# Timing of the residual reload for the second pair of batches in the decoder tail

A Trainium2 kernel in Tile, reviewed for correctness before it was run.

## The reference

~~~python
import numpy as np
import jax
import jax.numpy as jnp
def _softmax(x, axis=-1):
    return jax.nn.softmax(x, axis=axis)
def _gelu(x):
    return jax.nn.gelu(x, approximate=True)
def _silu(x):
    return jax.nn.silu(x)
def _sigmoid(x):
    return jax.nn.sigmoid(x)
def _layernorm(x, axis=-1, eps=1e-05):
    m = jnp.mean(x, axis=axis, keepdims=True)
    v = jnp.var(x, axis=axis, keepdims=True)
    return (x - m) / jnp.sqrt(v + eps)
def _scatter_add(tgt, idx, src, axis=0):
    return tgt.at[idx].add(src)
def _segment_sum(src, seg, n):
    return jax.ops.segment_sum(src, seg, n)
kernel_name = 'mk_decoder_postln_d1_seqx_r2_ede1ac'
def setup_inputs(seed: int=0):
    np.random.seed(seed)
    _w = jnp.asarray
    def _rec_inputs():
        import jax
        import jax.numpy as jnp
        _rk = jax.random.key(seed)
        x = -0.0003929 + 0.9999 * jax.random.normal(jax.random.fold_in(_rk, 1), (4, 1024, 512), jnp.float32)
        _lenS = 1024 - jax.random.randint(jax.random.fold_in(_rk, 7), (4,), 0, max(1, 1024 // 4) + 1, jnp.int32)
        _lenS2 = 2048 - jax.random.randint(jax.random.fold_in(_rk, 8), (4,), 0, max(1, 2048 // 4) + 1, jnp.int32)
        _ctx_1024P = jax.random.normal(jax.random.fold_in(_rk, 11), (4, 16, 512), jnp.float32)
        _ctx_1024c = jax.random.dirichlet(jax.random.fold_in(_rk, 511), 0.3 * jnp.ones((16,), jnp.float32), (4, 2048))
        _ctx_1024t = jnp.einsum('bsk,bkd->bsd', _ctx_1024c, _ctx_1024P)
        _ctx_1024t = _ctx_1024t * jax.lax.rsqrt(jnp.mean(jnp.square(_ctx_1024t)) + 1e-12) * 0.953939
        ctx_1024 = -1.52775e-05 + 0.999936 * (_ctx_1024t + 0.3 * jax.random.normal(jax.random.fold_in(_rk, 611), (4, 2048, 512), jnp.float32))
        fside_BxSx1_0 = -0.00265932 + 1.00408 * jax.random.normal(jax.random.fold_in(_rk, 12), (4, 1024, 1), jnp.float32)
        return (x, ctx_1024, fside_BxSx1_0)
    x, ctx_1024, fside_BxSx1_0 = _rec_inputs()
    def _L0_attn_setup():
        import jax, jax.numpy as jnp
        import numpy as np
        B, S, F, H = (2, 512, 512, 16)
        def _lin(x, w, b):
            return jnp.einsum('bsf,of->bso', x, w) + b
        key = jax.random.key(seed)
        ks = jax.random.split(key, 16)
        sc = 0.02
        d = {'x': jax.random.normal(ks[0], (B, S, F), jnp.float32)}
        names = ['wq', 'wk', 'wv', 'vq', 'vk', 'vv', 'wo']
        for i, n in enumerate(names):
            d[n + '_w'] = jax.random.normal(ks[1 + 2 * i], (F, F), jnp.float32) * sc
            d[n + '_b'] = jax.random.normal(ks[2 + 2 * i], (F,), jnp.float32) * sc
        return d
    _L0_attn_all = _L0_attn_setup()
    _L0_attn_in = {k: v for k, v in _L0_attn_all.items() if k in ('wq_w', 'wq_b', 'wk_w', 'wk_b', 'wv_w', 'wv_b', 'vq_w', 'vq_b', 'vk_w', 'vk_b', 'vv_w', 'vv_b', 'wo_w', 'wo_b')}
    del _L0_attn_all
    def _L0_xattn_setup():
        import jax, jax.numpy as jnp
        import numpy as np
        from jax import lax
        KERNEL_SIZE = 2
        DILATION = 1
        key = jax.random.key(seed)
        k1, k2, k3, k4, k5 = jax.random.split(key, 5)
        bsz, h_size, seq_len = (8, 512, 512)
        z1ss = jax.random.normal(k1, (bsz, 2 * h_size, seq_len), dtype=jnp.float32)
        uss = jax.random.normal(k2, (bsz, 4 * h_size, seq_len), dtype=jnp.float32)
        z0 = jax.random.normal(k3, (bsz, 2 * h_size, 1), dtype=jnp.float32)
        weight = 0.01 * jax.random.normal(k4, (4 * h_size, h_size, KERNEL_SIZE), dtype=jnp.float32)
        bias = 0.01 * jax.random.normal(k5, (4 * h_size,), dtype=jnp.float32)
        return {'z1ss': z1ss, 'uss': uss, 'z0': z0, 'weight': weight, 'bias': bias}
    _L0_xattn_all = _L0_xattn_setup()
    _L0_xattn_in = {k: v for k, v in _L0_xattn_all.items() if k in ('weight', 'bias')}
    del _L0_xattn_all
    def _L0_ffn_setup():
        import jax, jax.numpy as jnp
        import numpy as np
        B, S, D_IN, D_OUT = (16, 2048, 512, 512)
        ACT_BITS = 8
        QB = float(2 ** (ACT_BITS - 1) - 1)
        key = jax.random.key(seed)
        k1, k2, k3 = jax.random.split(key, 3)
        x = jax.random.normal(k1, (B, S, D_IN), dtype=jnp.float32)
        ternary_weight = jax.random.randint(k2, (D_OUT, D_IN), 0, 3, dtype=jnp.int32)
        bias = jax.random.normal(k3, (D_OUT,), dtype=jnp.float32)
        act_scale = (jnp.max(jnp.abs(x)) / QB).astype(jnp.float32)
        return {'x': x, 'ternary_weight': ternary_weight, 'bias': bias, 'act_scale': act_scale}
    _L0_ffn_all = _L0_ffn_setup()
    _L0_ffn_in = {k: v for k, v in _L0_ffn_all.items() if k in ('ternary_weight', 'bias', 'act_scale')}
    del _L0_ffn_all
    return {'x': x, 'ctx_1024': ctx_1024, 'fside_BxSx1_0': fside_BxSx1_0, 'L0_attn_wq_w': _L0_attn_in['wq_w'], 'L0_attn_wq_b': _L0_attn_in['wq_b'], 'L0_attn_wk_w': _L0_attn_in['wk_w'], 'L0_attn_wk_b': _L0_attn_in['wk_b'], 'L0_attn_wv_w': _L0_attn_in['wv_w'], 'L0_attn_wv_b': _L0_attn_in['wv_b'], 'L0_attn_vq_w': _L0_attn_in['vq_w'], 'L0_attn_vq_b': _L0_attn_in['vq_b'], 'L0_attn_vk_w': _L0_attn_in['vk_w'], 'L0_attn_vk_b': _L0_attn_in['vk_b'], 'L0_attn_vv_w': _L0_attn_in['vv_w'], 'L0_attn_vv_b': _L0_attn_in['vv_b'], 'L0_attn_wo_w': _L0_attn_in['wo_w'], 'L0_attn_wo_b': _L0_attn_in['wo_b'], 'L0_xattn_weight': _L0_xattn_in['weight'], 'L0_xattn_bias': _L0_xattn_in['bias'], 'L0_ffn_ternary_weight': _L0_ffn_in['ternary_weight'], 'L0_ffn_bias': _L0_ffn_in['bias'], 'L0_ffn_act_scale': _L0_ffn_in['act_scale']}
def reference(x, ctx_1024, fside_BxSx1_0, L0_attn_wq_w, L0_attn_wq_b, L0_attn_wk_w, L0_attn_wk_b, L0_attn_wv_w, L0_attn_wv_b, L0_attn_vq_w, L0_attn_vq_b, L0_attn_vk_w, L0_attn_vk_b, L0_attn_vv_w, L0_attn_vv_b, L0_attn_wo_w, L0_attn_wo_b, L0_xattn_weight, L0_xattn_bias, L0_ffn_ternary_weight, L0_ffn_bias, L0_ffn_act_scale):
    import jax
    import jax.numpy as jnp
    def _L0_attn_ref(x, wq_w, wq_b, wk_w, wk_b, wv_w, wv_b, vq_w, vq_b, vk_w, vk_b, vv_w, vv_b, wo_w, wo_b):
        import jax, jax.numpy as jnp
        import numpy as np
        B, S, F, H = (2, 512, 512, 16)
        def _lin(x, w, b):
            return jnp.einsum('bsf,of->bso', x, w) + b
        b, s, f = x.shape
        hc = f // H
        q = _lin(_lin(x, wq_w, wq_b), vq_w, vq_b)
        k = _lin(_lin(x, wk_w, wk_b), vk_w, vk_b)
        v = _lin(_lin(x, wv_w, wv_b), vv_w, vv_b)
        q = q.reshape(b, s, hc, H).transpose(2, 0, 1, 3)
        k = k.reshape(b, s, hc, H).transpose(2, 0, 1, 3)
        v = v.reshape(b, s, hc, H).transpose(2, 0, 1, 3)
        scale = jnp.sqrt(jnp.asarray(H, q.dtype))
        scores = jnp.einsum('cbqh,cbkh->cbqk', q, k) / scale
        attn = jax.nn.softmax(scores, axis=-1)
        o = jnp.einsum('cbqk,cbkh->cbqh', attn, v)
        o = o.reshape(H, b, s, hc).transpose(1, 2, 0, 3).reshape(b, s, f)
        return _lin(o, wo_w, wo_b)
    def _L0_xattn_ref(z1ss, uss, z0, weight, bias):
        import jax, jax.numpy as jnp
        import numpy as np
        from jax import lax
        KERNEL_SIZE = 2
        DILATION = 1
        h_size = z1ss.shape[1] // 2
        z1h, z1c = (z1ss[:, :h_size], z1ss[:, h_size:])
        z0h, z0c0 = (z0[:, :h_size], z0[:, h_size:])
        z0c = jnp.concatenate([z0c0, z1c], axis=2)[:, :, :-1]
        pad = (KERNEL_SIZE - 1) * DILATION
        b = z1h.shape[0]
        hid = jnp.broadcast_to(z0h, (b, h_size, pad))
        xp = jnp.concatenate([hid, z1h], axis=2)
        conv = lax.conv_general_dilated(xp, weight, window_strides=(1,), padding='VALID', rhs_dilation=(DILATION,), dimension_numbers=('NCH', 'OIH', 'NCH'))
        out = uss + conv + bias[None, :, None]
        it, ot, gt, ft = jnp.split(out, 4, axis=1)
        it, ot, gt, ft = (jax.nn.sigmoid(it), jax.nn.sigmoid(ot), jnp.tanh(gt), jax.nn.sigmoid(ft))
        ct = ft * z0c + it * gt
        ht = ot * jnp.tanh(ct)
        return jnp.concatenate([ht, ct], axis=1)
    def _L0_ffn_ref(x, ternary_weight, bias, act_scale):
        import jax, jax.numpy as jnp
        import numpy as np
        B, S, D_IN, D_OUT = (16, 2048, 512, 512)
        ACT_BITS = 8
        QB = float(2 ** (ACT_BITS - 1) - 1)
        scale = jnp.maximum(act_scale, 1e-05)
        x_int = jnp.clip(jnp.round(x / scale), -QB, QB)
        x_dq = jnp.nan_to_num(x_int * scale, nan=0.0, posinf=10000.0, neginf=-10000.0)
        w = ternary_weight.astype(jnp.float32) - 1.0
        return jnp.einsum('bsi,oi->bso', x_dq, w) + bias
    x = _layernorm(x + _L0_attn_ref(x, L0_attn_wq_w, L0_attn_wq_b, L0_attn_wk_w, L0_attn_wk_b, L0_attn_wv_w, L0_attn_wv_b, L0_attn_vq_w, L0_attn_vq_b, L0_attn_vk_w, L0_attn_vk_b, L0_attn_vv_w, L0_attn_vv_b, L0_attn_wo_w, L0_attn_wo_b), axis=-1)
    x = _layernorm(x + _L0_xattn_ref(x, ctx_1024, fside_BxSx1_0, L0_xattn_weight, L0_xattn_bias), axis=-1)
    x = _layernorm(x + _L0_ffn_ref(x, L0_ffn_ternary_weight, L0_ffn_bias, L0_ffn_act_scale), axis=-1)
    return x
_drawn_inputs = setup_inputs
def setup_inputs(seed=0):
    import zlib
    import numpy as np
    out = dict(_drawn_inputs(seed))
    spreads = {}
    factors = {'fside_BxSx1_0': 4.228,
     'L0_attn_wq_w': 8.0,
     'L0_attn_wq_b': 8.0,
     'L0_attn_wk_w': 8.0,
     'L0_attn_wk_b': 200.0,
     'L0_attn_wv_w': 6.848,
     'L0_attn_wv_b': 5.765,
     'L0_attn_vq_w': 8.0,
     'L0_attn_vq_b': 8.0,
     'L0_attn_vk_w': 8.0,
     'L0_attn_vk_b': 200.0,
     'L0_attn_vv_w': 5.189,
     'L0_attn_vv_b': 13.521,
     'L0_attn_wo_w': 3.566,
     'L0_xattn_bias': 21.478,
     'L0_attn_wo_b': 26.159}
    for name, (base, spread) in spreads.items():
        noise = np.random.default_rng([zlib.crc32(name.encode()), seed]).standard_normal(out[name].shape)
        drawn = base * np.exp(spread * noise) if base else spread * noise
        out[name] = jnp.asarray(drawn.astype(out[name].dtype))
    for name, factor in factors.items():
        out[name] = (out[name] * factor).astype(out[name].dtype)
    return out
~~~

## The kernel before

This version deadlocked:

~~~text
DeadlockException: Deadlock detected!
Tile y1_23870 (needed by I-23871, InstDMACopy from kernel.py::63) is waiting for a slot of tag 'v_sb0' of pool 'shared' (bufs=1); all of that tag's slots are held by y2_0_22888.
Tile po1_2_24012 (needed by I-24013, InstMatmult from kernel.py::142) is waiting for a slot of tag 'o' of pool 'ps_o' (bufs=2); all of that tag's slots are held by po1_0_23993, po1_1_24001.
If the tiles on a line above must be live at the same time, raise bufs= for their tag or give some of them another tag.
  line 807, in kernel: with tile.TileContext(nc) as tc:
~~~

~~~python
from contextlib import ExitStack
import concourse.bass as bass
import concourse.tile as tile
from concourse import mybir
from concourse._compat import with_exitstack
from concourse.masks import make_identity
F32 = mybir.dt.float32
AF = mybir.ActivationFunctionType
ALU = mybir.AluOpType
AX = mybir.AxisListType
PSUM = bass.MemoryType.PSUM
P = 128
B, S, D = 4, 1024, 512
NH, HD = 32, 16
NG = 8
FT = D // P
NT = S // P
VW = HD + 1
EPS = 1e-5
QB = 127.0
MAGIC = 12582912.0
FLT_MAX = 3.4028234663852886e38
@with_exitstack
def decoder_kernel(ctx: ExitStack, tc: tile.TileContext, a, out):
    nc = tc.nc
    outer = ctx.enter_context(tc.tile_pool(name="outer", bufs=1))
    ident = outer.tile([P, P], F32, tag="ident", name="ident")
    make_identity(nc, ident)
    eps = outer.tile([P, 1], F32, tag="eps", name="eps")
    nc.gpsimd.memset(eps, EPS)
    dram = ctx.enter_context(tc.tile_pool(name="dram", bufs=1, space=bass.MemoryType.DRAM))
    attn_d = [dram.tile([D, S], F32, tag=f"attn{b}", name=f"attn{b}") for b in range(B)]
    shared = ctx.enter_context(tc.tile_pool(name="shared", bufs=1))
    hand = Handed(tc, a, shared, attn_d, eps)
    with ExitStack() as attn:
        attention(attn, tc, a, attn_d, ident, shared, hand)
    with ExitStack() as rest:
        tail(rest, tc, a, out, ident, eps, hand)
class Handed:
    def __init__(self, tc, a, shared, attn_d, eps):
        self.eps = eps
        self.nc, self.a, self.shared, self.attn_d = tc.nc, a, shared, attn_d
        self.big, self.y, self.stats = {}, {}, {}
    def tokens(self, b, name):
        if b < 2:
            t = self.shared.tile([P, NT, NH * VW + 15], F32, tag="v_sb0", name=name)
            return t[:, :, 0:D]
        return self.shared.tile([P, NT, D], F32, tag="w_qk", name=name)
    def load_w_o(self):
        self.w_o = self.shared.tile([P, FT, D], F32, tag="w_v", name="w_o")
        self.b_o = self.shared.tile([P, D], F32, tag="b_o", name="b_o")
        self.nc.sync.dma_start(self.b_o, self.a["wo_b"].partition_broadcast(P))
        self.nc.sync.dma_start(self.w_o, self.a["wo_wT"].rearrange("(t p) f -> p t f", p=P))
    def load_attention(self, b, big):
        self.big[b] = big
        self.nc.sync.dma_start(
            big[:, 0 : FT * S].rearrange("p (t s) -> p t s", t=FT),
            self.attn_d[b].rearrange("(t p) s -> p t s", p=P),
        )
    def load_residual(self, b):
        nc = self.nc
        self.y[b] = self.tokens(b, f"y{b}")
        nc.sync.dma_start(self.y[b], self.a["x"][b].rearrange("(t p) f -> p t f", p=P))
        self.stats[b] = self.shared.tile([P, NT, 6], F32, tag=f"stats1_{b // 2}", name=f"stats1_{b}")
        if b % 2 == 0:
            for t in range(NT):
                nc.gpsimd.tensor_add(self.y[b][:, t, :], self.y[b][:, t, :], self.b_o)
    def means(self, stats, pool, name, t0=0, n=NT):
        mv = pool.tile(
            [P, NT, 2], F32, tag="mv", bufs=1 if pool is self.shared else 3, name=f"mv{name}_{t0}"
        )
        for t in range(t0, t0 + n):
            self.nc.vector.bn_aggr(mv[:, t, :], stats[:, t, :])
        return mv
    def deviations(self, mv, pool, name, t0=0, n=NT):
        nc = self.nc
        rstd = pool.tile(
            [P, NT], F32, tag="rstd", bufs=1 if pool is self.shared else 3, name=f"rstd{name}_{t0}"
        )
        nc.scalar.activation(rstd[:, t0 : t0 + n], mv[:, t0 : t0 + n, 1], AF.Sqrt, bias=self.eps, scale=1.0)
        nc.vector.reciprocal(rstd[:, t0 : t0 + n], rstd[:, t0 : t0 + n])
        return rstd
    def norm_stats(self, stats, pool, name):
        mv = self.means(stats, pool, name)
        return mv, self.deviations(mv, pool, name)
    def normalised(self, dst, src, mv, rstd, t):
        self.nc.vector.tensor_scalar(
            dst, src, mv[:, t, 0:1], rstd[:, t : t + 1], ALU.subtract, ALU.mult
        )
    def first_norm(self, b):
        x1 = self.big[b].rearrange("p (t s) -> p t s", t=NT)
        made = []
        def part(t0):
            if t0 == 0:
                made.extend(self.norm_stats(self.stats[b], self.shared, f"1_{b}"))
                self.nc.vector.tensor_copy(x1[:, :, 0], self.z0[:, b, :])
            for t in (t0, t0 + 1):
                self.normalised(x1[:, t, 1 : D + 1], self.y[b][:, t, :], *made, t)
        return x1, [lambda t0=t0: part(t0) for t0 in range(0, NT, 2)]
    def load_conv(self, m, pool):
        if m % 2 == 0:
            w = self.shared.tile([P, 6, S], F32, tag="qk3", name=f"w{m}")
        else:
            w = pool.tile([P, 6, S], F32, tag="w", name=f"w{m}")
        w = w.rearrange("p a s -> p (a s)").rearrange("p (i k o) -> p i k o", i=FT, k=3)
        for i in range(FT):
            self.nc.sync.dma_start(w[:, i, 0:2, :], self.a["conv_wT"][m % 4, i * P : (i + 1) * P, :, :])
        return w
    def sum_taps(self, w):
        for i in range(FT):
            self.nc.gpsimd.tensor_add(w[:, i, 2, :], w[:, i, 0, :], w[:, i, 1, :])
    def load_rest(self):
        nc, a, const = self.nc, self.a, self.shared
        self.z0 = const.tile([P, B, NT], F32, tag="z0", name="z0")
        nc.sync.dma_start(self.z0, a["fside"])
        self.b_c = const.tile([P, 16], F32, tag="b_c", name="b_c")
        nc.sync.dma_start(self.b_c, a["conv_b"])
        self.w_f = const.tile([P, FT, D], F32, tag="w_f", name="w_f")
        nc.gpsimd.dma_start(self.w_f, a["ternary_wT"].rearrange("(t p) f -> p t f", p=P))
        self.b_f = const.tile([P, D], F32, tag="b_f", name="b_f")
        nc.sync.dma_start(self.b_f, a["ffn_b"].partition_broadcast(P))
        self.magic = const.tile([P, 1], F32, tag="magic", name="magic")
        nc.gpsimd.memset(self.magic, MAGIC)
        self.sc = const.tile([P, 6], F32, tag="sc", name="sc")
        nc.sync.dma_start(self.sc[:, 0:1], a["act_scale"].partition_broadcast(P))
    def prepare_rest(self):
        nc = self.nc
        nc.gpsimd.tensor_scalar_add(self.w_f, self.w_f, -1.0)
        raw, scale, inv, ok, fin, tmp = (self.sc[:, i : i + 1] for i in range(6))
        nc.vector.tensor_tensor(ok, raw, raw, ALU.is_equal)
        nc.vector.tensor_scalar(fin, raw, FLT_MAX, None, ALU.is_le)
        nc.vector.tensor_mul(ok, ok, fin)
        nc.vector.tensor_scalar(tmp, raw, 1e-5, FLT_MAX, ALU.max, ALU.min)
        nc.vector.reciprocal(inv, tmp)
        nc.vector.tensor_mul(inv, inv, ok)
        nc.vector.tensor_mul(scale, tmp, ok)
        self.scale, self.inv = scale, inv
    def project(self, b, t, cols, pt, bias=False):
        nc = self.nc
        attn_t = self.big[b][:, 0 : FT * S].rearrange("p (t s) -> p t s", t=FT)
        for f in range(FT):
            nc.tensor.matmul(
                pt, attn_t[:, f, t * P : (t + 1) * P], self.w_o[:, f, cols], start=f == 0, stop=f == FT - 1
            )
        y = self.y[b]
        if bias:
            nc.vector.tensor_add(y[:, t, cols], y[:, t, cols], self.b_o[:, cols])
        nc.vector.tensor_add(y[:, t, cols], pt, y[:, t, cols])
        if cols.stop == D:
            nc.vector.bn_stats(self.stats[b][:, t, :], y[:, t, :])
def attention(ctx, tc, a, attn_d, ident, shared, hand):
    nc = tc.nc
    const = ctx.enter_context(tc.tile_pool(name="aconst", bufs=1))
    w_qk = shared.tile([P, 2 * FT, D], F32, tag="w_qk", name="w_qk")
    w_q, w_k = w_qk[:, 0:FT, :], w_qk[:, FT : 2 * FT, :]
    w_v = shared.tile([P, FT, D], F32, tag="w_v", name="w_v")
    b_q = const.tile([P, FT], F32, tag="b_q", name="b_q")
    b_k = const.tile([P, FT], F32, tag="b_k", name="b_k")
    b_v = const.tile([P, D], F32, tag="b_v", name="b_v")
    def big_slot(b, name):
        return shared.tile([P, NT * (D + 1)], F32, tag=f"big{b % 2}", name=name)
    def load_x(b):
        t = big_slot(b, f"xT{b}")[:, 0 : FT * S].rearrange("p (t s) -> p t s", t=FT)
        for f in range(FT):
            nc.sync.dma_start(t[:, f, :], a["xT"][b, f * P : (f + 1) * P, :])
        return t
    once = ctx.enter_context(tc.tile_pool(name="aonce", bufs=1))
    v_sb = []
    for i in range(2):
        t = (once if i else shared).tile([P, NT, NH * VW + 15], F32, tag=f"v_sb{i}", name=f"v_sb{i}")
        nc.gpsimd.memset(t, 1.0)
        v_sb.append(t)
    ones_row = once.tile([P, 1], F32, tag="ones_row", name="ones_row")
    nc.vector.tensor_reduce(
        ones_row, ident.rearrange("p (j r) -> p r j", j=4)[:, HD, :], AX.X, ALU.add
    )
    q_ts, k_ts, rbcs = [], [], []
    for n, pool in ((3, shared), (1, once)):
        t = pool.tile([P, 2 * n, S], F32, tag=f"qk{n}", name=f"qk{n}")
        for i in range(n):
            nc.gpsimd.memset(t[:, i, :], 0.0)
            q_ts.append(t[:, i, :])
            nc.vector.tensor_copy(t[:, n + i, :], ones_row.to_broadcast([P, S]))
            k_ts.append(t[:, n + i, :])
    negs = []
    for i in range(2):
        t = once.tile([P, 32], F32, tag=f"neg{i}", name=f"neg{i}")
        nc.gpsimd.memset(t, 0.0)
        negs.append(t)
    for i in range(2):
        t = once.tile([P, S], F32, tag=f"rbc{i}", name=f"rbc{i}")
        nc.gpsimd.memset(t, 0.0)
        rbcs.append(t)
    packs = ctx.enter_context(tc.tile_pool(name="packs", bufs=1))
    small = ctx.enter_context(tc.tile_pool(name="asmall", bufs=2))
    dpool = ctx.enter_context(tc.tile_pool(name="rec_d", bufs=2, space=bass.MemoryType.DRAM))
    ctx.enter_context(tc.manual_schedule())
    setup = ExitStack()
    sp = setup.enter_context(tc.tile_pool(name="setup", bufs=2))
    xts = {}
    rows_of_v = big_slot(1, "rows_of_v")[:, 0 : 2 * FT * D].rearrange("p (t m) -> p t m", m=D)
    setup_ps = ExitStack()
    ps = setup_ps.enter_context(tc.tile_pool(name="setup_ps", bufs=8, space=PSUM))
    idle = sp.tile([P, P], F32, tag="idle", bufs=1, name="idle")
    nc.vector.memset(idle, 0.0)
    pt = ps.tile([P, P], F32, tag="ps", name="idle_ps")
    for n in range(10):
        nc.tensor.matmul(pt, idle, idle, start=True, stop=True)
    for which, (w, v, dst) in enumerate((("wq", "vq", b_q), ("wk", "vk", b_k), ("wv", "vv", None))):
        w_n = sp.tile([P, FT, D], F32, tag="w_n", name=f"w_n{which}")
        v_t = sp.tile([P, FT, D], F32, tag="v_t", name=f"v_t{which}")
        for m in range(FT):
            rows = slice(m * P, (m + 1) * P)
            nc.sync.dma_start(w_n[:, m, :], a[f"{w}_w"][rows, :])
            (nc.scalar if which == 0 else nc.sync).dma_start(v_t[:, m, :], a[f"{v}_wT"][rows, :])
        v_n = w_v if which == 2 else rows_of_v[:, which * FT : (which + 1) * FT, :]
        w_b = sp.tile([P, D], F32, tag="w_b", name=f"w_b{which}")
        v_b = sp.tile([P, FT], F32, tag="v_bc", name=f"v_b{which}")
        if dst is None:
            dst = sp.tile([P, FT], F32, tag="b_vc", bufs=1, name="b_vc")
        def bias(w=w, v=v, dst=dst, v_n=v_n, w_b=w_b, v_b=v_b):
            nc.sync.dma_start(v_n, a[f"{v}_w"].rearrange("(t p) m -> p t m", p=P))
            nc.sync.dma_start(w_b, a[f"{w}_b"].partition_broadcast(P))
            nc.sync.dma_start(v_b, a[f"{v}_bc"])
            nc.vector.tensor_mul(v_n, v_n, w_b.unsqueeze(1).to_broadcast([P, FT, D]))
            nc.vector.tensor_reduce(dst, v_n, AX.X, ALU.add)
            nc.vector.tensor_add(dst, dst, v_b)
        if which == 2:
            bias()
            b_d = dpool.tile([D], F32, tag="b_v", bufs=1, name="b_vd")
            nc.gpsimd.dma_start(b_d.rearrange("(t p) -> p t", p=P), dst)
            nc.gpsimd.dma_start(b_v, b_d.partition_broadcast(P))
            break
        if which == 1:
            xts[0] = load_x(0)
        bias()
        w_d = (w_q, w_k)[which]
        pts = [ps.tile([P, D], F32, tag="ps", name=f"fold{which}_{f}") for f in range(FT)]
        for m in range(FT):
            for f in range(FT):
                nc.tensor.matmul(
                    pts[f], w_n[:, m, f * P : (f + 1) * P], v_t[:, m, :], start=m == 0, stop=m == FT - 1
                )
        for f in range(FT):
            if f % 2:
                nc.scalar.copy(w_d[:, f, :], pts[f])
            else:
                nc.vector.tensor_copy(w_d[:, f, :], pts[f])
    setup_ps.close()
    ps_st = ctx.enter_context(tc.tile_pool(name="ps_st", bufs=4, space=PSUM))
    ps_nat = ctx.enter_context(tc.tile_pool(name="ps_nat", bufs=2, space=PSUM))
    units = [(b, g) for b in range(B) for g in range(NG)]
    NU = len(units)
    QW = 256
    HS = 32
    def to_quadrants(u, which, packed):
        dst = (q_ts, k_ts)[which][u % 4]
        for j in range(4):
            h = u % 2 * 4 + j
            nc.sync.dma_start(dst[32 * j : 32 * j + HD, :], packed[h * HD : (h + 1) * HD, :])
        if which == 0 and u >= 4:
            nc.sync.dma_start(dst[HD::32, :], dst[HD + 1 :: 32, :])
    late_rows = []
    def project(p, which, t0, n, packed):
        b, gg = divmod(p, 4)
        w, bias = ((w_q, b_q), (w_k, b_k))[which]
        cols = slice(t0, t0 + n)
        pt = ps_st.tile([P, QW], F32, tag="st", name=f"proj{p}_{which}_{t0}")
        for f in range(FT):
            nc.tensor.matmul(
                pt[:, 0:n], w[:, f, gg * P : (gg + 1) * P], xts[b][:, f, cols], start=f == 0, stop=f == FT - 1
            )
        nc.scalar.activation(packed[:, cols], pt[:, 0:n], AF.Identity, bias=bias[:, gg : gg + 1], scale=1.0)
        if t0 + n == S:
            to_quadrants(2 * p, which, packed)
            if which == 0 and p > 0:
                late_rows.append(lambda: to_quadrants(2 * p + 1, 0, packed))
            else:
                to_quadrants(2 * p + 1, which, packed)
    def fold_v(f, half):
        cols = slice(half * QW, half * QW + QW)
        pt = ps_st.tile([P, QW], F32, tag="st", name=f"fold2_{f}_{half}")
        for m in range(FT):
            nc.tensor.matmul(
                pt, w_n[:, m, f * P : (f + 1) * P], v_t[:, m, cols], start=m == 0, stop=m == FT - 1
            )
        nc.scalar.copy(w_v[:, f, cols], pt)
    def project_v(b, t, half):
        pt = ps_st.tile([P, QW], F32, tag="st", name=f"v{b}_{t}_{half}")
        cols = slice(half * QW, half * QW + QW)
        for f in range(FT):
            nc.tensor.matmul(
                pt, xts[b][:, f, t * P : (t + 1) * P], w_v[:, f, cols], start=f == 0, stop=f == FT - 1
            )
        nc.vector.tensor_add(
            v_sb[b % 2][:, t, 16 * half * VW : 16 * (half + 1) * VW].rearrange("p (c h) -> p c h", h=VW)[
                :, :, 0:HD
            ],
            pt.rearrange("p (c h) -> p c h", h=HD),
            b_v[:, cols].rearrange("p (c h) -> p c h", h=HD),
        )
    packed_of = {}
    def qk_pieces(p, which):
        def piece(t0, n):
            if t0 == 0:
                packed_of[p, which] = packs.tile(
                    [P, S], F32, tag=f"packed{which}", name=f"packed{p}_{which}"
                )
            project(p, which, t0, n, packed_of[p, which])
        parts = [(0, 176), (176, 176), (352, 176), (528, 176), (704, 160), (864, 160)]
        return [lambda part=part: piece(*part) for part in parts]
    def v_pieces(b, t):
        return [lambda half=half: project_v(b, t, half) for half in range(2)]
    def out_piece(b, t, half):
        pt = ps_st.tile([P, QW], F32, tag="st", name=f"po{b}_{t}_{half}")
        hand.project(b, t, slice(half * QW, half * QW + QW), pt)
    mxs, turned, o_sbs = {}, {}, {}
    def nat(u, i, pair, apart=False):
        qt, kh = divmod(i, 2)
        if i == 0 and pair == 0:
            mxs[u] = small.tile([P, NT, 4, 2], F32, tag="mx", name=f"mx{u}")
        if apart:
            pts = [ps_st.tile([P, 512], F32, tag="st", name=f"nats{u}_{i}_{pair}_{n}") for n in range(2)]
        else:
            pt = ps_nat.tile([P, 2, 512], F32, tag="nat", name=f"nat{u}_{i}_{pair}")
            pts = [pt[:, n, :] for n in range(2)]
        for n in range(2):
            r = 32 * (2 * pair + n)
            nc.tensor.matmul(
                pts[n],
                q_ts[u % 4][r : r + 32, qt * P : (qt + 1) * P],
                k_ts[u % 4][r : r + 32, kh * 512 : kh * 512 + 512],
                start=True,
                stop=True,
            )
        def reduce():
            if apart:
                for n in range(2):
                    j = 2 * pair + n
                    nc.vector.tensor_reduce(
                        mxs[u][:, qt, j, kh : kh + 1], pts[n], AX.X, ALU.max, negate=True
                    )
            else:
                nc.vector.tensor_reduce(
                    mxs[u][:, qt, 2 * pair : 2 * pair + 2, kh], pt, AX.X, ALU.max, negate=True
                )
            if i % 8 == 7 and pair == 1:
                half = i // 8
                ts = slice(4 * half, 4 * half + 4)
                nc.vector.tensor_tensor(
                    negs[half][:, 0:16].rearrange("p (c t) -> p t c", t=4),
                    mxs[u][:, ts, :, 0],
                    mxs[u][:, ts, :, 1],
                    ALU.min,
                )
                turned[u, half] = small.tile([P, 32], F32, tag=f"turned{half}", name=f"turned{u}_{half}")
                nc.vector.transpose(turned[u, half], negs[half])
        return reduce
    rows_d = {}
    def shift(u, half, first):
        if first:
            rows_d[u, half] = dpool.tile([4, 32, 32], F32, tag=f"rows_d{half}", name=f"rows_d{u}_{half}")
            nc.sync.dma_start(rows_d[u, half].rearrange("i c r -> (i c) r"), turned[u, half])
            return
        for j in range(4):
            r = 32 * j + HD
            nc.sync.dma_start(
                q_ts[u % 4][r : r + 1, 512 * half : 512 * half + 512].rearrange(
                    "p (t i r) -> p t i r", t=4, i=4
                ),
                rows_d[u, half][:, 4 * j : 4 * j + 4, :].rearrange("i t r -> t i r"),
            )
    ats = {}
    def scores(u, i, pair, wide=False):
        qq, kp = divmod(i, 4)
        made = []
        if wide:
            both = ps_nat.tile([P, 2, 512], F32, tag="nat", name=f"stw{u}_{i}_{pair}")
        for n in range(2):
            j = 2 * pair + n
            if wide:
                made.append((j, both[:, n, :]))
            else:
                made.append((j, ps_st.tile([P, 512], F32, tag="st", name=f"st{u}_{i}_{j}")))
        for k in range(2):
            kt = 2 * kp + k
            for j, st in made:
                r = 32 * j
                nc.tensor.matmul(
                    st[:, k * QW : k * QW + QW],
                    k_ts[u % 4][r : r + 32, kt * P : (kt + 1) * P],
                    q_ts[u % 4][r : r + 32, qq * QW : qq * QW + QW],
                    start=True,
                    stop=True,
                )
        def exponentials():
            for j, st in made:
                at = atp.tile([P, 512], F32, tag="at", name=f"at{u}_{i}_{j}")
                nc.scalar.activation(at, st, AF.Exp, scale=0.25)
                ats[u, i, j] = at
        return exponentials
    def weigh(u, i):
        b, g = units[u]
        qq, half = divmod(i, 2)
        av = ps_st.tile([P, QW], F32, tag="st", name=f"av{u}_{i}")
        for n in range(4):
            kt = 4 * half + n
            for j in range(4):
                c = 4 * g + j
                nc.tensor.matmul(
                    av[32 * j : 32 * j + 32, :],
                    v_sb[b % 2][:, kt, c * VW : c * VW + 32],
                    ats[u, 2 * i + n // 2, j][:, n % 2 * QW : n % 2 * QW + QW],
                    start=n == 0,
                    stop=n == 3,
                )
        if i == 0:
            o_sbs[u] = obuf.tile([P, S], F32, tag="o_sb", name=f"o_sb{u}")
        o = o_sbs[u][:, qq * QW : qq * QW + QW]
        if half == 0:
            nc.scalar.copy(o, av)
        else:
            nc.vector.tensor_add(o, av, o)
        if i == 7:
            stages.extend([lambda k=k: normalise(u, k) for k in range(4)])
    recs = {}
    def normalise(u, stage):
        b, g = units[u]
        o_sb, rbc = o_sbs[u], rbcs[u % 2]
        if stage == 0:
            den = small.tile([P, 32], F32, tag="den", name=f"den{u}")
            for j in range(4):
                nc.sync.dma_start(
                    den[32 * j : 32 * j + 32, :],
                    o_sb[32 * j + HD : 32 * j + HD + 1, :].rearrange("p (q r) -> p q r", r=32),
                )
            recs[u] = den
        elif stage == 1:
            rec = small.tile([P, 32], F32, tag="rec", name=f"rec{u}")
            nc.vector.reciprocal(rec, recs[u])
            rec_d = dpool.tile([4, S], F32, tag="rec_d", name=f"rec_d{u}")
            nc.sync.dma_start(rec_d.rearrange("j (q r) -> (j q) r", r=32), rec)
            recs[u] = rec_d
        elif stage == 2:
            for j in range(4):
                nc.sync.dma_start(
                    rbc[32 * j : 32 * j + HD, :], recs[u][j, :].partition_broadcast(HD)
                )
        else:
            o_n = onp.tile([P, 2, 512], F32, tag="o_n", name=f"o_n{u}")
            for half in range(2):
                cols = slice(512 * half, 512 * half + 512)
                nc.gpsimd.tensor_mul(
                    o_n[:, :, half * 256 : half * 256 + 256],
                    o_sb[:, cols].rearrange("p (s e) -> p e s", e=2),
                    rbc[:, cols].rearrange("p (s e) -> p e s", e=2),
                )
            for j in range(4):
                c = 4 * g + j
                for e in range(2):
                    r = c // 2 * 32 + e * HD
                    nc.sync.dma_start(
                        attn_d[c % 2 * 2 + b // 2][r : r + HD, b % 2 * 512 : b % 2 * 512 + 512],
                        o_n[32 * j : 32 * j + HD, e, :],
                    )
    weighing = []
    stages = []
    outs = [(0, t) for t in range(NT)] + [(2, t) for t in range(5)]
    out_pieces = [lambda b=b, t=t, half=half: out_piece(b, t, half) for b, t in outs for half in range(2)]
    folds = [lambda f=f, half=half: fold_v(f, half) for f in range(FT) for half in range(2)]
    for piece in qk_pieces(0, 0) + qk_pieces(0, 1) + folds[:5]:
        piece()
    for u in range(-1, NU):
        fill = []
        if (u + 3) % 2 == 0 and (u + 3) // 2 < NU // 2:
            fill += qk_pieces((u + 3) // 2, 0)
        elif u % 2 == 0 and u // 2 + 1 < NU // 2:
            fill += qk_pieces(u // 2 + 1, 1)
        if u == -1:
            fill = folds[5:] + fill
            fill += [piece for t in range(NT) for piece in v_pieces(0, t)]
        elif units[u][0] + 1 < B:
            fill += v_pieces(units[u][0] + 1, units[u][1])
        if u == -1:
            xts[1] = load_x(1)
        elif units[u][1] == 5 and units[u][0] + 2 < B:
            xts[units[u][0] + 2] = load_x(units[u][0] + 2)
        if u == -1 or u + 1 == NU:
            total, done = len(fill), 0
            for i in range(HS // 2):
                if u == -1:
                    after = [nat(0, i, 0), nat(0, i, 1, apart=True)]
                else:
                    after = [scores(u, i, i % 2), scores(u, i, 1 - i % 2, wide=True)]
                for work in after:
                    work()
                if i % 2 == 0 and weighing:
                    weigh(*weighing.pop(0))
                if u >= 0 and i % 2 == 1:
                    weighing.append((u, i // 2))
                if i == 1 and u >= 0:
                    hand.first_w = hand.load_conv(0, None)
                if i == 10 and u >= 0:
                    hand.sum_taps(hand.first_w)
                if i < 2 and u >= 0:
                    shift(u, 1, i == 0)
                if i in (8, 10) and u == -1:
                    shift(0, 0, i == 8)
                if i in (2, 5, 8, 11) and stages:
                    stages.pop(0)()
                until = total * (i + 1) // (HS // 2)
                for piece in fill[done:until]:
                    piece()
                done = until
        else:
            for h in range(HS):
                i, half = divmod(h, 2)
                for work in (nat(u + 1, i, half), scores(u, i, 1 - half)):
                    work()
                if h % 4 == 1 and weighing:
                    weigh(*weighing.pop(0))
                if h in (1, 3):
                    shift(u, 1, h == 1)
                if h in (17, 19):
                    shift(u + 1, 0, h == 17)
                if h == 2 and late_rows:
                    late_rows.pop()()
                if h % 4 == 3:
                    weighing.append((u, h // 4))
                    if fill:
                        fill.pop(0)()
                    elif u > 24 or u == 24 and h > 24:
                        out_pieces.pop(0)()
                if h in (5, 9, 13, 20) and stages:
                    stages.pop(0)()
                if h == 5 and u == 24:
                    hand.load_w_o()
                    hand.load_attention(0, big_slot(0, "big0"))
                    hand.load_residual(0)
                    hand.load_rest()
                if h == 21 and u == 24:
                    hand.prepare_rest()
                if h == 5 and u == 29:
                    hand.load_attention(2, big_slot(1, "big2"))
                    hand.load_residual(2)
            assert not fill
        if u == -1:
            setup.close()
            atp = ctx.enter_context(tc.tile_pool(name="at", bufs=14))
            obuf = ctx.enter_context(tc.tile_pool(name="obuf", bufs=2))
            onp = ctx.enter_context(tc.tile_pool(name="onp", bufs=1))
    assert not out_pieces
    while weighing:
        weigh(*weighing.pop(0))
    stages.pop(0)()
    for part in hand.first_norm(0)[1]:
        part()
    while stages:
        stages.pop(0)()
def tail(ctx, tc, a, out, ident, eps, hand):
    nc = tc.nc
    bigs = ctx.enter_context(tc.tile_pool(name="bigs", bufs=1))
    wp = ctx.enter_context(tc.tile_pool(name="convw", bufs=1))
    fir = ctx.enter_context(tc.tile_pool(name="fir", bufs=2))
    stat = ctx.enter_context(tc.tile_pool(name="stat", bufs=2))
    cp = ctx.enter_context(tc.tile_pool(name="ctx", bufs=2))
    qp = ctx.enter_context(tc.tile_pool(name="quant", bufs=4))
    ps_c = ctx.enter_context(tc.tile_pool(name="ps_c", bufs=2, space=PSUM))
    ps_a = ctx.enter_context(tc.tile_pool(name="ps_a", bufs=2, space=PSUM))
    ps_o = ctx.enter_context(tc.tile_pool(name="ps_o", bufs=2, space=PSUM))
    ps_t = ctx.enter_context(tc.tile_pool(name="ps_t", bufs=2, space=PSUM))
    ctx.enter_context(tc.manual_schedule())
    b_f, scale, inv, b_c, magic = hand.b_f, hand.scale, hand.inv, hand.b_c, hand.magic
    now = 0
    later = []
    def after(steps, work):
        later.append((now + max(steps, 1), work))
    def step():
        nonlocal now
        now += 1
        due = [w for w in later if w[0] <= now]
        for w in due:
            later.remove(w)
        for w in due:
            w[1]()
    x1, firs = {}, {}
    def fir_parts(b):
        xf = fir.tile([P, 3, FT, 256], F32, tag="xf", name=f"xf{b}")
        pairs = x1[b][:, 0:FT, 0:D].rearrange("p t (m e) -> p t e m", e=2)
        shifted = x1[b][:, 0:FT, 1 : D + 1].rearrange("p t (m e) -> p t e m", e=2)
        nc.vector.tensor_tensor(xf[:, 0, :, :], pairs[:, :, 0, :], pairs[:, :, 1, :], ALU.subtract)
        nc.scalar.copy(xf[:, 2, :, :], pairs[:, :, 1, :])
        nc.vector.tensor_tensor(xf[:, 1, :, :], shifted[:, :, 1, :], pairs[:, :, 1, :], ALU.subtract)
        firs[b] = xf
    def project_out(b, tiles):
        for t in tiles:
            pt = ps_o.tile([P, D], F32, tag="o", name=f"po{b}_{t}")
            hand.project(b, t, slice(0, D), pt, bias=b % 2 == 1)
            step()
    def first_norm(b):
        x1[b], parts = hand.first_norm(b)
        parts.append(lambda: fir_parts(b))
        parts[0]()
        for n, part in zip((1, 2, 3, 4) if b == 1 else (1, 2, 2, 3), parts[1:]):
            after(n, part)
    ys2, stats2 = {}, {}
    us = {}
    order = [(n, t, b) for n, bs in enumerate(((0, 2), (1, 3))) for t in range(4) for b in bs]
    def load_ctx(k):
        if k < len(order):
            n, t, b = order[k]
            us[b, t] = cp.tile([P, 4, D], F32, tag="u", name=f"u{b}_{t}")
            nc.sync.dma_start(us[b, t], a["ctx"][b].rearrange("(g t p) s -> t p g s", g=4, p=P)[t])
    def gate(b, t, g, w, between=None):
        xf, u = firs[b], us[b, t]
        o = g * P
        pa = ps_a.tile([P, 256], F32, tag="a", name=f"pa{b}_{t}_{g}")
        pt = ps_c.tile([P, 2, 256], F32, tag="c", name=f"pc{b}_{t}_{g}")
        for dst, tap in ((pt[:, 0, :], 0), (pt[:, 1, :], 1), (pa, 2)):
            if tap == 1 and between:
                between()
            for i in range(FT):
                nc.tensor.matmul(dst, w[:, i, tap, o : o + P], xf[:, tap, i, :], start=i == 0, stop=i == FT - 1)
        ug = u[:, g, :].rearrange("p (m e) -> p e m", e=2)
        nc.vector.tensor_add(ug, pt, ug)
        nc.vector.tensor_add(ug, pa.unsqueeze(1).to_broadcast([P, 2, 256]), ug)
        nc.scalar.activation(
            u[:, g, :],
            u[:, g, :],
            AF.Tanh if g == 2 else AF.Sigmoid,
            bias=b_c[:, 4 * g + t : 4 * g + t + 1],
            scale=1.0,
        )
    def combine(b, t, k, last):
        u, y = us[b, t], ys2[b]
        ig, og, gg, fg = (u[:, i, :] for i in range(4))
        nc.gpsimd.tensor_mul(gg, ig, gg)
        nc.gpsimd.tensor_mul(fg, fg, x1[b][:, 4 + t, 0:D])
        nc.gpsimd.tensor_add(fg, fg, gg)
        def second():
            nc.scalar.activation(ig, fg, AF.Tanh)
            nc.gpsimd.tensor_add(y[:, 4 + t, :], fg, x1[b][:, 4 + t, 1 : D + 1])
            nc.gpsimd.tensor_mul(og, og, ig)
            nc.gpsimd.tensor_add(y[:, t, :], og, x1[b][:, t, 1 : D + 1])
            load_ctx(k + 2)
        def third():
            nc.vector.bn_stats(stats2[b][:, 4 + t, :], y[:, 4 + t, :])
            nc.vector.bn_stats(stats2[b][:, t, :], y[:, t, :])
        after(2 if last else 1, second)
        after(4 if last else 3, third)
    def second_norm(b, ahead):
        y = ys2[b]
        mv = hand.means(stats2[b], stat, f"2_{b}")
        made = []
        def two(t):
            if t == 0:
                made.append(hand.deviations(mv, stat, f"2_{b}"))
            for tt in (t, t + 1):
                hand.normalised(y[:, tt, :], y[:, tt, :], mv, made[0], tt)
        if ahead:
            two(0)
            quantise(b, 0)
            quantise(b, 1)
        else:
            after(1, lambda: two(0))
        for t in range(2, NT, 2):
            after(t // 2 + (not ahead), lambda t=t: two(t))
    xqs, xq_ts, stats3 = {}, {}, {}
    def quantise(b, t):
        x2 = ys2[b][:, t, :]
        xq = qp.tile([P, D], F32, tag="xq", name=f"xq{b}_{t}")
        nc.scalar.activation(xq, x2, AF.Identity, bias=magic, scale=inv)
        nc.vector.tensor_scalar(xq, xq, MAGIC, QB, ALU.subtract, ALU.min)
        nc.vector.tensor_scalar(xq, xq, -QB, scale, ALU.max, ALU.mult)
        xqs[b, t] = xq
    def turn(b, t):
        tr = ps_t.tile([P, FT, P], F32, tag="t", name=f"tr{b}_{t}")
        for f in range(FT):
            nc.tensor.transpose(tr[:, f, :], xqs[b, t][:, f * P : (f + 1) * P], ident)
        xq_t = qp.tile([P, FT, P], F32, tag="xq_t", name=f"xq_t{b}_{t}")
        nc.scalar.copy(xq_t, tr)
        xq_ts[b, t] = xq_t
    def feed(b, t):
        pt = ps_o.tile([P, D], F32, tag="o", name=f"pf{b}_{t}")
        for f in range(FT):
            nc.tensor.matmul(pt, xq_ts[b, t][:, f, :], hand.w_f[:, f, :], start=f == 0, stop=f == FT - 1)
        return pt
    def residual(b, t, pt):
        x2 = ys2[b][:, t, :]
        nc.vector.tensor_add(x2, pt, x2)
        nc.vector.bn_stats(stats3[b][:, t, :], x2)
    def third_norm(b, t0, n, spread):
        y = ys2[b]
        mv = hand.means(stats3[b], stat, f"3_{b}", t0, n)
        def finish(ts):
            for t in ts:
                hand.normalised(y[:, t, :], y[:, t, :], mv, rstds[b, t0], t)
                nc.sync.dma_start(out[b, t * P : (t + 1) * P, :], y[:, t, :])
        def deviations():
            rstds[b, t0] = hand.deviations(mv, stat, f"3_{b}", t0, n)
            if not spread:
                finish(range(t0, t0 + n))
        if not spread:
            deviations()
            return
        after(2, deviations)
        for m in range(n // 2):
            after(3 + m, lambda ts=(t0 + 2 * m, t0 + 2 * m + 1): finish(ts))
    def ff_bias(b, t):
        x2 = ys2[b][:, t, :]
        nc.vector.tensor_add(x2, x2, b_f)
    rstds = {}
    def feed_forward(batches):
        tiles = [(b, t) for b in batches for t in range(NT)]
        for b in batches:
            stats3[b] = stat.tile([P, NT, 6], F32, tag="stats3", name=f"stats3_{b}")
        quantise(*tiles[2])
        for k, (b, t) in enumerate(tiles):
            if 0 < k < len(tiles) - 1:
                turn(*tiles[k + 1])
            pt = feed(b, t)
            if k + 3 < len(tiles):
                quantise(*tiles[k + 3])
            ff_bias(b, t)
            residual(b, t, pt)
            end = len(tiles) - k
            group = {3: 2, 2: 1, 1: 1}.get(end, 4 if t % 4 == 3 else 0)
            if group:
                third_norm(b, t + 1 - group, group, end > 3)
            step()
    w_next = hand.first_w
    x1[0] = hand.big[0].rearrange("p (t s) -> p t s", t=NT)
    load_ctx(0)
    load_ctx(1)
    big1 = bigs.tile([P, NT * (D + 1)], F32, tag="big", name="big1")
    project_out(2, (5,))
    fir_parts(0)
    project_out(2, (6, 7))
    hand.load_attention(1, big1)
    first_norm(2)
    k = 0
    for n, batches in enumerate(((0, 2), (1, 3))):
        if n:
            for b in batches:
                if b == 3:
                    after(2, lambda: first_norm(1))
                project_out(b, range(NT))
            first_norm(3)
        for b in batches:
            ys2[b] = hand.tokens(b, f"y2_{b}")
            stats2[b] = stat.tile([P, NT, 6], F32, tag="stats2", name=f"stats2_{b}")
        for t in range(4):
            w = w_next
            for b in batches:
                for g in range(4):
                    last = (b, t, g) == (batches[1], 3, 3)
                    gate(b, t, g, w, (lambda: [turn(batches[0], tt) for tt in (0, 1)]) if last else None)
                    if g == 3:
                        combine(b, t, k, last)
                        if t == 3 and b == batches[0]:
                            after(3, lambda b=b: second_norm(b, True))
                    if b == batches[0] and g == 0 and (n, t) != (1, 3):
                        w_next = hand.load_conv(4 * n + t + 1, wp)
                        after(3, lambda w=w_next: hand.sum_taps(w))
                    step()
                k += 1
        after(4, lambda b=batches[1]: second_norm(b, False))
        if n == 0:
            after(1, lambda: hand.load_attention(3, hand.shared.tile([P, NT * (D + 1)], F32, tag="big0", name="big3")))
            after(11, lambda: hand.load_residual(1))
            after(18, lambda: hand.load_residual(3))
        feed_forward(batches)
    while later:
        step()
def kernel(**inputs):
    import numpy as np
    import concourse.bacc as bacc
    from concourse.bass_utils import run_bass_kernel_spmd
    def at(name):
        return np.asarray(inputs[name])
    laid = {
        "x": at("x"),
        "xT": at("x").transpose(0, 2, 1),
        "ctx": at("ctx_1024"),
        "fside": at("fside_BxSx1_0").reshape(B, NT, P).transpose(2, 0, 1),
        "wo_wT": at("L0_attn_wo_w").T,
        "wo_b": at("L0_attn_wo_b"),
        "conv_wT": at("L0_xattn_weight").reshape(4, FT, P, D, 2).transpose(1, 3, 4, 0, 2).reshape(FT, D, 2, 4 * P),
        "conv_b": at("L0_xattn_bias").reshape(16, P).T,
        "ternary_wT": at("L0_ffn_ternary_weight").T,
        "ffn_b": at("L0_ffn_bias"),
        "act_scale": at("L0_ffn_act_scale").reshape(1),
    }
    for n in "qkv":
        laid[f"w{n}_w"] = at(f"L0_attn_w{n}_w")
        laid[f"w{n}_b"] = at(f"L0_attn_w{n}_b")
        laid[f"v{n}_wT"] = at(f"L0_attn_v{n}_w").T
        laid[f"v{n}_w"] = at(f"L0_attn_v{n}_w")
        laid[f"v{n}_bc"] = at(f"L0_attn_v{n}_b").reshape(FT, P).T
    nc = bacc.Bacc("TRN2", target_bir_lowering=False, num_devices=1)
    arrays, aps = {}, {}
    for name, v in laid.items():
        v = np.ascontiguousarray(v)
        arrays[f"in_{name}"] = v
        aps[name] = nc.dram_tensor(f"in_{name}", v.shape, mybir.dt.from_np(v.dtype), kind="ExternalInput").ap()
    out = nc.dram_tensor("out", (B, S, D), F32, kind="ExternalOutput").ap()
    with tile.TileContext(nc) as tc:
        decoder_kernel(tc, aps, out)
    r = run_bass_kernel_spmd(nc, [arrays], core_ids=[0])
    return r.results[0]["out"]
~~~

## The change

The tail processes batches 0 and 2, then batches 1 and 3, and the second pair reuses the SBUF slots of the first pair's token tiles. While the first pair's feed-forward still runs, the code queues loads of the second pair's attention output and residual input so that they arrive before the projection needs them. The change places the load of batch 1's residual two steps later in that sequence. It is meant to follow batch 0's last stores and still be ahead of `project_out(1, ...)`.

~~~diff
--- before.py
+++ after.py
@@ -766,9 +766,9 @@
                 k += 1
         after(4, lambda b=batches[1]: second_norm(b, False))
         if n == 0:
             after(1, lambda: hand.load_attention(3, hand.shared.tile([P, NT * (D + 1)], F32, tag="big0", name="big3")))
-            after(11, lambda: hand.load_residual(1))
+            after(13, lambda: hand.load_residual(1))
             after(18, lambda: hand.load_residual(3))
         feed_forward(batches)
     while later:
         step()
~~~

## The check

The check is the build for the chip, then a run in the instruction-level simulator with its race detector on. The run must end, and the outputs must be finite and agree with the reference within bounds. The ways it can end:

A. it passes
B. a data race: two accesses to the same memory (SBUF, PSUM or DRAM) that nothing orders, a PSUM bank conflict among them
C. a semaphore race: a wait that different increments can meet, or an increment or clear that is not ordered with a wait and can change what the wait sees
D. deadlock or hang: instructions wait on each other for ever, whether the build finds the cycle, the simulator stops, or the run times out
E. NaN or inf turns up in an output or on the way
F. wrong values: finite, but they differ from the reference by more than the check allows
G. a read of memory that was never written or still holds another tile's data, or an access out of bounds
H. the build refuses the kernel: no space, an operand or instruction that the hardware rules do not allow, or a check of the builder such as low-precision accumulation
I. the chip stops the program with an error

## The review, before the run

**Slot of tag `v_sb0` (bufs=1).** It is used in the order `v_sb0`, `y0`, `y2_0`, `y1`, `y2_1`. `y1` is first written by a `nc.sync` DMA in `load_residual(1)`. `y2_0` is last read by the `nc.sync.dma_start(out[b, ...], y[:, t, :])` calls in `finish`. Both sit on the same in-order queue, so the `y1` load must be issued after every batch-0 store.

Let N be `now` when the `after(...)` calls for n == 0 are made. In `feed_forward`, iteration k runs at `now` = N+k.
- Batch 0's last group is at k=7 (t=7, end=9, group 4, spread).
- `after(2, deviations)` falls due at N+9. The `after(3 + m, ...)` stores fall due at N+10 and N+11.
- With 11, the load also fell due at N+11. It had been appended to `later` first, so it ran ahead of the stores of tiles 6 and 7. That is exactly the reported cycle.
- With 13, the load falls due at N+13, after both stores. No later line touches `y2_0`: its quantise, bias and residual work ends at k=7. The slot can be released.

**Second line of the old report.** `po1_2` waited because `po1_0` and `po1_1` could not be added into `y1`. This is a consequence, not a second cycle. `project_out(1, ...)` starts at N+16, so `self.y[1]` exists and its load is queued.

**Behind the load on the sync queue.** Batch 2's stores fall due at N+14 and N+15, and others come directly at k=13, 14 and 15. None of them is needed to free `y2_0`, so no new cycle arises.

**Slot of tag `w_qk`.** `load_residual(3)` falls due at N+18. Batch 2's last store is issued in k=15, before the step to N+16. `y3` is first used at N+24. The old build never got this far on the queue, but the order is right.

**Second pair, which the old build did not reach.**
- `first_norm(1)` falls due at N+26, two steps after the last `project_out(1)` at N+23. Its parts run to N+29 and `fir_parts(1)` runs at N+30.
- `first_norm(3)` starts at N+32 and `firs[3]` is set at N+35. Gate (3,0,0) runs at N+36.
- `mv` and `rstd` in `shared` (bufs=1) are remade at N+32, after their last use at N+29.
- `y2_1` is first written at N+36, after `y1`'s last read at N+29. `y2_3` is first written at N+40, after `y3`'s last read at N+34.
- `xf` has two slots, and `xf0` and `xf2` are finished before N.
- `big3` takes `big0` at N+1, after the last `x1[0]` read. `big1` is overwritten by `x1[1]` only after its projections.
- `stats1_0` and `stats1_1` were last read in the first pair's norms.
- Conv weights alternate between `qk3` and `w`. `w4` is loaded when `w2` is done, and `w5` when `w3` is done.
- The second `feed_forward` repeats the first one's liveness of `mv`, `rstd`, `xq`, `xq_t` and `stats3`, and the first one got through scheduling.

**PSUM.** The four tail pools use 2+2+2+2 banks. In `gate`, taps 0 and 1 share a bank, but tap 0's group closes before tap 1's `start`. By the PSUM page of the Trainium skill, that start clears status bits over the bank and leaves the data, so tap 0's result survives.

**Races.** Pool tiles, including the DRAM `attn_d`, are tracked by access. The edit adds no untracked memory.

**Uninitialised reads.** `x1` is filled by `z0` in column 0 and by `normalised` in columns 1 to 512. Partial `mv` and `rstd` tiles are read only at `t0..t0+n`.

**Numerics.** The edit changes no arithmetic. The two-tap identity expands correctly for even and odd columns, and the head/batch reshape into `attn_d` matches the reference. Quantising with a reciprocal and the magic constant can flip a rare rounding.

**Least trusted place.** The `after` counts around `load_residual(1)` deserve the least trust: the margin is one full step, since 12 would also work.

A 0.88, B 0.02, C 0.01, D 0.04, E 0.01, F 0.02, G 0.01, H 0.01, I 0.00
Forecast: A

## The result

The version passed the check. It also gave the right result on a Trainium2 chip.

## Why

**The slot of tag `v_sb0`.** The pool gives this tag one slot. In code order the tail first fills it with `y2_0`, batch 0's second-norm result, and then with `y1`, whose first write is the `nc.sync.dma_start(self.y[b], ...)` in `load_residual(1)`. The last readers of `y2_0` are the stores in `finish`, `nc.sync.dma_start(out[b, t * P : (t + 1) * P, :], y[:, t, :])`. Stores and load are issued on the same sync queue under `manual_schedule`, so the load must be issued after the last store.

**The count.** Let N be `now` when `feed_forward` starts for batches 0 and 2; trip k runs at N+k.
- Batch 0's last group closes at k = 7, with group 4 and spread on.
- `after(2, deviations)` falls due at N+9.
- `after(3 + m, ...)` puts the stores of tiles 4 and 5 at N+10 and of tiles 6 and 7 at N+11.

**What the earlier try shows.** With `after(11, ...)` the load also fell due at N+11. It was appended before `feed_forward` began, and `due` keeps the order of `later`, so it ran before `finish` for tiles 6 and 7. The load then stood ahead of those stores on the sync queue, waiting for `y2_0` to be freed. The stores that would free it stood behind the load.

The build reported exactly that: `y1_23870` waiting on `y2_0_22888`. The line about `po1_2` is a consequence. `po1_0` and `po1_1` hold both slots of `ps_o` until they are added into `y1`, which was never loaded.

**What the change does.** With 13 the load falls due at N+13, after both stores. Batch 2's stores at N+14 and N+15, and those issued directly at k = 13, 14 and 15, come behind the load. None of them is needed to free `y2_0`.

**Window of safe counts.** By the same count, 12 would also come after the stores. The upper end is 16: `project_out(1, ...)` first runs at N+16 and reads `self.y[b]`, so 17 would leave that entry missing while the kernel is being traced. Neither 12, 16 nor 17 was run.

**Data order.** Queue order only removes the cycle. The *DMA: Bandwidth & Descriptors* page of the Trainium skill says two DMAs on one queue are not ordered in completion. The overwrite of the slot is therefore protected by the wait on the tile's release, which the framework inserts.

**Slot of tag `w_qk`.** `load_residual(3)` falls due at N+18. Batch 2's last store is issued in trip k = 15, before the step to N+16, so `y3` takes the slot from `y2_2` in the right order. `y3` is first used at N+24.

**The second pair.** `y1` is last read by `first_norm(1)` at N+29 and `y2_1` is first written at N+36. `y3` is last read at N+34 and `y2_3` is first written at N+40. The passing build and run agree with this.

**Values.** The edit changes no arithmetic. The outputs agreed with the reference in the simulator and on the chip.

**Not settled.** No run shows how long the load waits, or whether 13 is faster or slower than another count in the window.

## On a chip

For this version the chip run answered the question of values for the inputs that were run: the result was right on a Trainium2. DMA completion, which the DMA page of the Trainium skill says is not first-in-first-out per issuing engine, meets here the wait on the tile's release, which the framework inserts; the simulator's race detector reported no access left unordered, and one right chip run alone would not show that. How the moved load affects run time rests on nothing shown.

## The review in hindsight

The forecast of A was right. The step that decided it was the count on the sync queue: "the load also fell due at N+11. It had been appended to `later` first, so it ran ahead of the stores of tiles 6 and 7." It explains the printed deadlock to the exact step and shows why 13 clears it. Calling the `po1_2` line "a consequence, not a second cycle" was also right, and the review went on to the second pair of batches.

There are two small flaws. The review says `first_norm(1)` comes "two steps after the last `project_out(1)` at N+23", but N+26 is three steps after N+23; the `after(2, ...)` is queued at N+24. The slip changes nothing. And "the margin is one full step" covers only the early side. The late side, at most 16 because `project_out(1, ...)` reads `self.y[1]` at N+16, was used for safety but never stated as a bound.

## What to carry to other kernels

When a load reuses a single-slot tile, list the last readers of the old tile and check whether they are issued on the same in-order queue as the load. If they are, every one must be issued first. With work queued by step counts, compute the due step of both sides, and for equal steps check which was appended first: here a tie at one step was the whole deadlock. Bound the count from the other side too, by the first use of the loaded tile.
